# A change to a kernel

A Trainium2 kernel in raw Bass. Each change is traced through the code before it is run; then its result is given, and at the end why.

## The reference

~~~python
import numpy as np
import jax
import jax.numpy as jnp
def _softmax(x, axis=-1):
    return jax.nn.softmax(x, axis=axis)
def _gelu(x):
    return jax.nn.gelu(x, approximate=True)
def _silu(x):
    return jax.nn.silu(x)
def _sigmoid(x):
    return jax.nn.sigmoid(x)
def _layernorm(x, axis=-1, eps=1e-05):
    m = jnp.mean(x, axis=axis, keepdims=True)
    v = jnp.var(x, axis=axis, keepdims=True)
    return (x - m) / jnp.sqrt(v + eps)
def _scatter_add(tgt, idx, src, axis=0):
    return tgt.at[idx].add(src)
def _segment_sum(src, seg, n):
    return jax.ops.segment_sum(src, seg, n)
kernel_name = 'mk_gnn_resnorm_d2_gnn_r8_4d85a6'
def setup_inputs(seed: int=0):
    np.random.seed(seed)
    _w = jnp.asarray
    def _rec_inputs():
        import jax
        import jax.numpy as jnp
        _gk = jax.random.key(seed)
        x = -0.000202 + 1 * jax.random.normal(jax.random.fold_in(_gk, 1), (6250, 128), jnp.float32)
        src = jax.random.randint(jax.random.fold_in(_gk, 2), (200000,), 0, 6250, jnp.int32)
        dst = jax.random.randint(jax.random.fold_in(_gk, 3), (200000,), 0, 6250, jnp.int32)
        _o = jnp.argsort(dst, stable=True)
        src = src[_o]
        dst = dst[_o]
        return (x, src, dst)
    x, src, dst = _rec_inputs()
    def _L0_gnn_setup():
        import jax, jax.numpy as jnp
        import numpy as np
        N = 6250
        E = 200000
        D = 128
        H = 4
        C = D // H
        SLOPE = 0.2
        key = jax.random.key(seed)
        k1, k2, k3, k4 = jax.random.split(key, 4)
        x = jax.random.normal(k1, (N, D), jnp.float32)
        edge_index = jax.random.randint(k2, (2, E), 0, N)
        W = jax.random.normal(k3, (D, D), jnp.float32) * (1.0 / np.sqrt(D))
        att = jax.random.normal(k4, (1, H, 2 * C), jnp.float32) * (1.0 / np.sqrt(2 * C))
        return {'x': x, 'edge_index': edge_index, 'W': W, 'att': att}
    _L0_gnn_all = _L0_gnn_setup()
    _L0_gnn_in = {k: v for k, v in _L0_gnn_all.items() if k in ('W', 'att')}
    del _L0_gnn_all
    def _L1_gnn_setup():
        import jax, jax.numpy as jnp
        import numpy as np
        N = 6250
        E = 100000
        D = 128
        K = 128
        L = 3
        EMB = 128
        EPS = 1e-05
        key = jax.random.key(seed)
        ks = jax.random.split(key, 12)
        s = 0.05
        return {'x': jax.random.normal(ks[0], (N, D), jnp.float32), 'edge_index': jax.random.randint(ks[1], (2, E), 0, N, dtype=jnp.int64), 'linA_w': jax.random.normal(ks[2], (L, K, 2 * D), jnp.float32) * s, 'linA_b': jax.random.normal(ks[3], (L, K), jnp.float32) * s, 'linB_w': jax.random.normal(ks[4], (L, 1, K), jnp.float32) * s, 'linB_b': jax.random.normal(ks[5], (L, 1), jnp.float32) * s, 'lin_w': jax.random.normal(ks[6], (L, D, 2 * D), jnp.float32) * s, 'lin_b': jax.random.normal(ks[7], (L, D), jnp.float32) * s, 'gamma': jnp.ones((L - 1, D), jnp.float32), 'beta': jnp.zeros((L - 1, D), jnp.float32), 'final_w': jax.random.normal(ks[8], (EMB, D), jnp.float32) * s, 'final_b': jax.random.normal(ks[9], (EMB,), jnp.float32) * s}
    _L1_gnn_all = _L1_gnn_setup()
    _L1_gnn_in = {k: v for k, v in _L1_gnn_all.items() if k in ('linA_w', 'linA_b', 'linB_w', 'linB_b', 'lin_w', 'lin_b', 'gamma', 'beta', 'final_w', 'final_b')}
    del _L1_gnn_all
    return {'x': x, 'src': src, 'dst': dst, 'L0_gnn_W': _L0_gnn_in['W'], 'L0_gnn_att': _L0_gnn_in['att'], 'L1_gnn_linA_w': _L1_gnn_in['linA_w'], 'L1_gnn_linA_b': _L1_gnn_in['linA_b'], 'L1_gnn_linB_w': _L1_gnn_in['linB_w'], 'L1_gnn_linB_b': _L1_gnn_in['linB_b'], 'L1_gnn_lin_w': _L1_gnn_in['lin_w'], 'L1_gnn_lin_b': _L1_gnn_in['lin_b'], 'L1_gnn_gamma': _L1_gnn_in['gamma'], 'L1_gnn_beta': _L1_gnn_in['beta'], 'L1_gnn_final_w': _L1_gnn_in['final_w'], 'L1_gnn_final_b': _L1_gnn_in['final_b']}
def reference(x, src, dst, L0_gnn_W, L0_gnn_att, L1_gnn_linA_w, L1_gnn_linA_b, L1_gnn_linB_w, L1_gnn_linB_b, L1_gnn_lin_w, L1_gnn_lin_b, L1_gnn_gamma, L1_gnn_beta, L1_gnn_final_w, L1_gnn_final_b):
    import jax
    import jax.numpy as jnp
    def _L0_gnn_ref(x, edge_index, W, att):
        import jax, jax.numpy as jnp
        import numpy as np
        N = 6250
        E = 200000
        D = 128
        H = 4
        C = D // H
        SLOPE = 0.2
        src = edge_index[0]
        dst = edge_index[1]
        xh = (x @ W).reshape(-1, H, C)
        xi = xh[dst]
        xj = xh[src]
        a_i, a_j = (att[..., :C], att[..., C:])
        alpha = (xi * a_i).sum(-1) + (xj * a_j).sum(-1)
        alpha = jax.nn.leaky_relu(alpha, SLOPE)
        amax = jax.ops.segment_max(alpha, dst, num_segments=N)
        amax = jnp.where(jnp.isfinite(amax), amax, 0.0)
        ex = jnp.exp(alpha - amax[dst])
        denom = jax.ops.segment_sum(ex, dst, num_segments=N)
        alpha = ex / (denom[dst] + 1e-16)
        msg = xj * alpha[..., None]
        out = jax.ops.segment_sum(msg, dst, num_segments=N)
        return out.reshape(-1, H * C)
    def _L1_gnn_ref(x, edge_index, linA_w, linA_b, linB_w, linB_b, lin_w, lin_b, gamma, beta, final_w, final_b):
        import jax, jax.numpy as jnp
        import numpy as np
        N = 6250
        E = 100000
        D = 128
        K = 128
        L = 3
        EMB = 128
        EPS = 1e-05
        src = edge_index[0]
        dst = edge_index[1]
        emb = x
        for l in range(L):
            h = emb
            if l > 0:
                mu = h.mean(axis=0)
                var = h.var(axis=0)
                h = (h - mu) * jax.lax.rsqrt(var + EPS) * gamma[l - 1] + beta[l - 1]
            x_i = h[dst]
            x_j = h[src]
            e = jnp.concatenate([x_i, x_j], axis=1)
            hk = jax.nn.relu(e @ linA_w[l].T + linA_b[l])
            w = jax.nn.sigmoid(hk @ linB_w[l].T + linB_b[l])
            msg = w * x_j
            prop = jax.ops.segment_sum(msg, dst, num_segments=N)
            emb = jax.nn.relu(jnp.concatenate([h, prop], axis=1) @ lin_w[l].T + lin_b[l])
        return emb @ final_w.T + final_b
    edge_index = jnp.stack([src, dst])
    x = _layernorm(x + _L0_gnn_ref(x, edge_index, L0_gnn_W, L0_gnn_att), axis=-1)
    x = _layernorm(x + _L1_gnn_ref(x, edge_index, L1_gnn_linA_w, L1_gnn_linA_b, L1_gnn_linB_w, L1_gnn_linB_b, L1_gnn_lin_w, L1_gnn_lin_b, L1_gnn_gamma, L1_gnn_beta, L1_gnn_final_w, L1_gnn_final_b), axis=-1)
    return x
_drawn_inputs = setup_inputs
def setup_inputs(seed=0):
    import zlib
    import numpy as np
    out = dict(_drawn_inputs(seed))
    spreads = {'L1_gnn_gamma': (1.0, 0.2), 'L1_gnn_beta': (0.0, 0.1)}
    factors = {'L1_gnn_linA_b': 7.428, 'L1_gnn_linB_b': 8.0}
    for name, (base, spread) in spreads.items():
        noise = np.random.default_rng([zlib.crc32(name.encode()), seed]).standard_normal(out[name].shape)
        drawn = base * np.exp(spread * noise) if base else spread * noise
        out[name] = jnp.asarray(drawn.astype(out[name].dtype))
    for name, factor in factors.items():
        out[name] = (out[name] * factor).astype(out[name].dtype)
    return out
~~~

## The kernel

This version passes the check below. Parts that the changes do not touch are left out, as marked.

~~~python
from contextlib import ExitStack, contextmanager
import numpy as np
import concourse.bass as bass
from concourse import mybir
F32 = mybir.dt.float32
I32 = mybir.dt.int32
BF16 = mybir.dt.bfloat16
ALU = mybir.AluOpType
ACT = mybir.ActivationFunctionType
P = 128
T = 4
GE = P * T
W = 32
S = 3
H = 4
U = 8
NB = 128
BU = 5
BL = 2 * BU
# ... lines 20 to 23 left out
BIG = 1e30
C_LP, C_A2, C_A1, C_LH, C_B, C_AB = (P * n for n in range(6))
C_BB, C_LB, C_GA, C_BE = (P * 6 + n for n in range(4))
PW = P * 6 + 4
# ... lines 28 to 32 left out
PREP_MORE = PREP_SRC + 5
PREP_IDX = PREP_MORE + 2 * T
def reached(k0, off, n, done=None):
    if done is not None and not done["ahead"]:
        return False
    return not isinstance(k0, int) or k0 + off >= n
def node_steps(eng, turns, order, per=BU):
    def step(turn, off, new=True):
        for lag, stage in order:
            if reached(turn * per, off, lag) and (new or off < lag):
                stage(turn, off - lag)
    for turn in range(2):
        for off in range(per):
            step(turn, off)
    with eng.Fori(2, turns) as turn:
        for off in range(per):
            step(turn, off)
    for off in range(max(lag for lag, stage in order)):
        step(turns, off, new=False)
class Window:
    def __init__(self, g, node, n, w, q, k):
        self.g, self.node, self.n, self.w, self.q, self.k = g, node, n, w, q, k
def gnn_kernel(nc, x, src, dst, W0, att, linA_w, linA_b, linB_w, linB_b, lin_w, lin_b, gamma, beta, final_w, final_b,
               out):
    N, D = x.shape
    E = src.shape[0]
    L = linA_w.shape[0]
    NBLK = 50
    NP = NB * NBLK
    NF = N // NB
    NR = N - NF * NB
    RS = NR // 16 * 16
# ... lines 65 to 68 left out
    GR = -(-E // GE)
# ... lines 70 to 77 left out
    NT = NBLK // BU
    TB = 3
# ... lines 80 to 82 left out
    SIB = (8, 16, NTB)
    REL_AT, SRC_AT = 4, 7
    TW = 2 * D
    NPAIR = NBLK // 2
    QB = 4
    NQ = -(-NBLK // QB)
# ... lines 89 to 94 stand in the diff
    NA = NP
    AC = max(NA, NBLK * TW // 2)
    C = D // H
    NW = 4 + 3 * L - 2
    IW = N // W + 2
    MAXW = (L + 1) * NG * (N // W)
    PADDST = 16 * N
    T0 = nc.dram_tensor("gat_rows", (NP, TW), F32, kind="Internal").ap()
# ... lines 103 to 109 left out
    with ExitStack() as ctx:
        def sb(name, shape, dt=F32):
            return ctx.enter_context(nc.sbuf_tensor(name, shape, dt))
        def sem(name):
            return ctx.enter_context(nc.semaphore(name))
        PS = [ctx.enter_context(nc.psum_tensor(f"ps{n}", [P, 512], F32)) for n in range(8)]
        xT = sb("xT", [P, NP])
        mh = sb("mh", [P, NA])
        acc = sb("acc", [P, 2, AC])
        hT = mh[:, 0:NP]
# ... lines 120 to 129 left out
        first = per_group[64:65, :]
# ... lines 131 to 138 left out
        G = sb("G", [P, U, T * TW])
        Grows = G[:, :, :].rearrange("p u (t c) -> p u t c", t=T)
        rel16 = G[0:QP, 0, 0:QW // 2].bitcast(BF16)
        ring = sb("ring", [P, 8, GE])
# ... lines 143 to 151 left out
        weighted = sb("weighted", [P, 4, T * D])
        R = weighted[:, 0:2, :]
# ... lines 154 to 172 left out
        flat = ring[:, :, :].rearrange("p a b -> p (a b)")
        def room(lo, width):
            return flat[:, lo:lo + BU * width].rearrange("p (u c) -> p u c", u=BU)
        tbl = flat[:, 0:4 * TB * TW].rearrange("p (u b c) -> p u b c", u=4, b=TB)
        xcols = flat[:, 4 * TB * TW:4 * TB * TW + 2 * TB * NB].rearrange("p (u n) -> p u n", u=2)
        xblk = room(BU * TW, D)
        atile = room(BL * TW, D)
        rows_all = acc[:, :, :].rearrange("p s n -> p (s n)")
# ... lines 181 to 192 stand in the diff
        bmv = sb("bmv", [P, BU, 2])
        bsd = sb("bsd", [P, BU, 1])
        bnm = sb("bnm", [P, BU, 1])
        brs = sb("brs", [P, BU, 1])
        params = sb("params", [P, L, PW])
        scaled = sb("scaled", [P, 4 * D])
        constB = sb("constB", [P, TW])
# ... lines 200 to 208 left out
        dsel = sb("dsel", [P, H])
# ... lines 210 to 213 left out
        ident = sb("ident", [P, P])
# ... lines 215 to 221 left out
        rep4 = sb("rep4", [H, P])
        dh = sb("dh", [P, H])
# ... lines 224 to 229 stand in the diff
        dst_loaded = sem("dst_loaded")
        src_loaded = sem("src_loaded")
# ... lines 232 to 235 left out
        prep = sem("prep")
        weightsT_ps = sem("weightsT_ps")
        weightsT_kept = sem("weightsT_kept")
# ... lines 239 to 246 left out
        x_tail = sem("x_tail")
        acc_cleared = sem("acc_cleared")
        x_in = [sem(f"x_in{n}") for n in range(BU)]
# ... lines 250 to 255 left out
        t1_out = sem("t1_out")
# ... lines 257 to 259 left out
        waited = sem("waited")
# ... lines 261 to 277 left out
        gat = dict(ahead=True, rows=rows_landed, window=window_landed, offsets=offsets_landed, **gat_sems)
# ... lines 279 to 287 left out
        x_free = sem("x_free")
        def one_by_one(sems, w):
# ... lines 290 to 296 stand in the diff
        ln_gat = sem("ln_gat")
        ln_y = sem("ln_y")
        ln_st = sem("ln_st")
        ln_mv = sem("ln_mv")
        ln_sd = sem("ln_sd")
        ln_rs = sem("ln_rs")
# ... lines 303 to 309 stand in the diff
        l_const = sem("l_const")
        l_tab_ps = sem("l_tab_ps")
        l_rows = sem("l_rows")
# ... lines 313 to 334 left out
        def nodes(turn, off, per=BU):
            return bass.ds(turn * (per * NB) + off * NB, NB)
        def spare(off):
            return BU + off % BU % (8 - BU)
        def spare_since(off):
            return next(n for n in range(1, BU + 1) if spare(off - n) == spare(off))
        def blocks(q):
# ... lines 342 to 347 stand in the diff
        def rest(q):
            n = len(blocks(q))
            return flat[:, q % 3 * (QB * D):q % 3 * (QB * D) + n * D].rearrange("p (b d) -> p b d", b=n)
        def pair_bank(j):
            return PS[j % 6]
        def a_bank(q):
            return PS[(NPAIR + q) % 6]
        def lh_bank(c):
            return PS[(NPAIR + NQ + c) % 6]
# ... lines 357 to 383 left out
        def windows_before(eng, q):
            eng.wait_ge(x_total, L + 1)
            return eng.value_load(windows[0:1, bass.ds(q, 1)], min_val=0, max_val=MAXW)
# ... lines 387 to 403 left out
        def _(sp):
# ... lines 405 to 481 left out
            def gat_offsets(k0, off):
                if reached(k0, off, U):
                    sp.wait_ge(gat["selT"], k0 + (off - 4))
                to, of = offsets_of_four(k0, off, P)
# ... lines 486 to 501 left out
            with extra_windows(sp, 0) as at:
                sp.wait_ge(x_free, at.w + (at.q + 1))
                sp.sem_inc(waited, 1)
# ... lines 505 to 523 stand in the diff
                for q in range(NQ):
# ... lines 525 to 531 stand in the diff
                    sp.dma_start(A3[lo * NB:(lo + n) * NB, :].rearrange("(b n) c -> n b c", n=NB),
                                 a3_ring[:, q % A3S, 0:n * S * D].rearrange("n (b c) -> n b c", c=S * D)).then_inc(a_out[q % A3S], 16)
                for u in range(A3S):
                    sp.wait_ge(a_out[u], 16 * (l + 1) * (2 if u < NQ - A3S else 1))
                def offsets(k0, off):
                    if reached(k0, off, U):
                        sp.wait_ge(mp["selT"], km + k0 + (off - 4))
                    to, of = offsets_of_four(k0, off, S * W)
                    sp.dma_start(to, of).then_inc(offs_in[off // 4], 16)
# ... lines 541 to 573 left out
        def _(pool):
# ... lines 575 to 607 left out
            for off in range(U):
                gather(T0, TW, 0, off, 0, None)
            with pool.Fori(1, NG // U - 1) as turn:
                k0 = turn * U
                for off in range(U):
                    gather(T0, TW, k0, off, k0, (gat["R"], k0 + (off - U + 1)))
            for off in range(REST):
# ... lines 615 to 627 stand in the diff
                pool.wait_ge(t1_out, 16 * NQ * (l + 1))
                for off in range(U):
                    gather(T1, TW, 0, off, kl + GR, None)
# ... lines 631 to 639 left out
        def _(act):
            for n in range(BU):
                lo, hi = n * NT, min((n + 1) * NT, NF)
# ... lines 643 to 687 left out
            def gat_pen(k0, off, done=gat):
# ... lines 689 to 691 left out
                nc.scalar.activation(pen[:, off % 2, :], selT16[:, off % 4, :], ACT.Identity, bias=negbig[:, 0:1],
                                     scale=BIG).then_inc(done["pen"], 1)
# ... lines 694 to 730 left out
            def copy_idx_extra(at):
                act.wait_ge(x_free, at.w + (at.q + 1))
                nc.scalar.copy(xidx[:, :], idx_all[:, bass.ds(at.g * T, T)]).then_inc(x_idx, 1)
            with extra_windows(act, 0) as at:
# ... lines 735 to 760 stand in the diff
                for off in range(U - LOOKAHEAD):
                    idx_ahead(l + 1, 0, off, U)
                def a_high(q):
                    act.wait_ge(l_a_ps, l * NQ + q + 1)
                    if q >= A3S:
                        act.wait_ge(a_out[q - A3S], 16 * (2 * l + 1))
                    nc.scalar.copy(split(q, 0), a_split(q)).then_inc(l_ahi, 1)
                def a_middle(q):
                    act.wait_ge(l_arem, l * NQ + q + 1)
                    nc.scalar.copy(split(q, 1), rest(q)).then_inc(l_amid, 1)
# ... lines 771 to 780 left out
                def gate_of(k0, off, done=mp):
                    act.wait_ge(done["logit"], km + k0 + (off + 1))
                    nc.scalar.activation(gate[:, off % 4, :], logit[:, off % 4, :], ACT.Sigmoid,
                                         bias=params[:, l, C_BB:C_BB + 1]).then_inc(done["gate"], 1)
# ... lines 785 to 804 left out
                for c in range(NEM):
                    nc.scalar.activation(hT[:, emb_nodes(c)], acc[:, 0, emb_nodes(c)], ACT.Relu,
                                         bias=lbias[:, :] if l > 0 else params[:, 0, C_LB:C_LB + 1]).then_inc(l_emb, 1)
# ... lines 808 to 810 left out
            def f_scale(turn, off):
# ... lines 812 to 815 left out
                nc.scalar.activation(xblk[0:NB, u, :], PS[u][0:NB, 0:D], ACT.Identity, bias=bnm[0:NB, u, :],
                                     scale=brs[0:NB, u, :]).then_inc(f_out, 1)
# ... lines 818 to 826 left out
        def _(dve):
# ... lines 828 to 885 left out
            for j in filter(by_dve, range(NTB)):
# ... lines 887 to 889 left out
                v.tensor_copy(tbl[:, j % 4, 0:n, D:2 * D].rearrange("n b (w h) -> n b w h", h=H),
                              out_bank(j)[:, :, D:D + H].unsqueeze(2).to_broadcast([NB, n, W, H])).then_inc(tbl_dve, 1)
                v.tensor_copy(tbl[:, j % 4, 0:n, 0:D], out_bank(j)[:, :, 0:D]).then_inc(tbl_dve, 1)
# ... lines 893 to 898 stand in the diff
            v.tensor_copy(counts, more).then_inc(more_copied, 1)
            dve.wait_ge(more_copied, 1)
            v.tensor_reduce(shift[32:33, :], counts, mybir.AxisListType.X, ALU.add).then_inc(more_copied, 1)
            dve.wait_ge(more_copied, 2)
            for q in range(L + 1):
                v.tensor_single_scalar(windows[0:1, q:q + 1], shift[32:33, :], float(q), ALU.mult).then_inc(x_total, 1)
# ... lines 905 to 1027 left out
            def gat_tt(k0, off, done=gat):
# ... lines 1029 to 1038 left out
                v.tensor_tensor(t2[:, 0, :, :], held["run"], e[:, 0:1, :].to_broadcast([P, 2, W]),
                                ALU.mult).then_inc(done["tt"], 1)
            def gat_acc(k0, off, done=gat):
                t2 = tt[:, off % 2, :, :].rearrange("p a (s n) -> p a s n", s=2)
                dve.wait_ge(done["tt"], 2 * k0 + (2 * off + 2))
                v.tensor_tensor(held["run"], t2[:, 0, :, :], t2[:, 1, :, :], ALU.add).then_inc(done["acc"], 1)
            gat_order = ((1, gat_mx), (2, gat_e8s), (2, gat_mnew), (5, gat_tt), (1, gat_mxs), (2, gat_al0), (0,
                gat_selT),
                         (1, gat_ma), (2, gat_dd), (2, gat_al1), (1, gat_hi), (2, gat_mkeep), (2, gat_al2), (1, gat_r1),
                         (0, gat_sel), (2, gat_al3), (1, gat_mid), (5, gat_acc), (1, gat_r2), (3, gat_R), (1, gat_rhs))
            def gat_step(k0, off, stop=U):
# ... lines 1050 to 1056 stand in the diff
            counts = windows_before(dve, 0), windows_before(dve, 1)
            load_bases(0, 0, U)
# ... lines 1059 to 1100 left out
            dve.sem_inc(x_free, 1)
            with extra_windows(dve, 0, counts) as at:
                now, k0 = one_by_one(gat_sems, at.w), GR + at.n
                dve.wait_ge(x_free, at.w + (at.q + 1))
                base[0] = at.node
# ... lines 1106 to 1108 left out
                              gat_al2, gat_al3, gat_mnew, gat_dd, gat_mkeep, gat_R, gat_tt, gat_acc):
                    stage(k0, 0, now)
# ... lines 1111 to 1176 stand in the diff
                    dve.wait_ge(l_bn, done5 + 2)
                    v.tensor_tensor(bn[:, 0:1], mv[:, 3:4], params[:, l - 1, C_GA:C_GA + 1], ALU.mult).then_inc(l_bn, 1)
                    dve.wait_ge(l_bn, done5 + 3)
                    v.tensor_scalar(scaled[:, 0:TW], params[:, l, C_LP:C_LP + TW], bn[:, 0:1], None,
                                    ALU.mult).then_inc(l_w, 1)
                    v.tensor_tensor(mv[:, 2:3], mv[:, 0:1], bn[:, 0:1], ALU.mult).then_inc(l_bn, 1)
                    dve.wait_ge(l_bn, done5 + 4)
                    v.tensor_tensor(bn[:, 1:2], params[:, l - 1, C_BE:C_BE + 1], mv[:, 2:3],
                                    ALU.subtract).then_inc(l_bn, 1)
                    dve.wait_ge(l_bn, done5 + 5)
                    v.tensor_copy(shiftB[:, :], bn[:, 1:2].to_broadcast([P, P])).then_inc(l_shift, 1)
                    v.tensor_scalar(scaled[:, TW:2 * TW], params[:, l, C_A1:C_A1 + TW], bn[:, 0:1], None,
                                    ALU.mult).then_inc(l_w, 1)
                    dve.wait_ge(l_const_ps, l)
                    v.tensor_copy(constB[:, 0:D], PS[7][:, 0:D]).then_inc(l_const, 1)
# ... lines 1192 to 1202 stand in the diff
                    v.tensor_copy(nodeP, pF[:, 5:6]).then_inc(l_consts, 1)
                for q in range(NQ + 1):
                    if q < NQ:
                        if q >= 3:
                            dve.wait_ge(l_alo, l * NQ + q - 2)
                        dve.wait_ge(l_ahi, l * NQ + q + 1)
                        v.tensor_tensor(rest(q), a_split(q), split(q, 0), ALU.subtract).then_inc(l_arem, 1)
                    if q > 0:
                        dve.wait_ge(l_amid, l * NQ + q)
# ... lines 1212 to 1254 left out
                    v.tensor_tensor(run, run, PS[2 + off % 2][:, 0:W], ALU.add).then_inc(done["acc"], 1)
# ... lines 1256 to 1323 left out
        def _(pe):
            mm, tr = nc.tensor.matmul, nc.tensor.transpose
# ... lines 1326 to 1371 left out
            for l in range(L):
                for n, c in enumerate((3 * D, D, 0, 2 * D)):
                    i = tr(PS[1 + l][:, n * D:n * D + D], wraw[:, l, c:c + D], ident[:, :])
# ... lines 1375 to 1381 stand in the diff
                pe.wait_ge(*done["rows"](0, k0, off))
                for t in range(T):
                    i = tr(PS[off % 2][:, P * t:P * t + P], Grows[:, off % U, t, D:2 * D], ident[:, :])
                i.then_inc(done["sjT"], 1)
            def gat_e8(k0, off, done=gat):
# ... lines 1387 to 1428 left out
            for off in range(REST + 4):
                gat_step(LAST, off, REST)
# ... lines 1431 to 1463 stand in the diff
                    mm(pair_bank(j)[:, TW:2 * TW], hT[:, node(2 * j + 1)], w[:, 0:TW], start=True,
                       stop=True).then_inc(l_tab_ps, 1)
                    if l > 0 and j == 0:
                        pe.wait_ge(l_shift, l)
                        mm(PS[7][:, 0:D], shiftB[:, :], params[:, l, C_LP:C_LP + D], start=True, stop=True)
                        mm(PS[7][:, D:TW], shiftB[:, :], params[:, l, C_A2:C_A2 + D], start=True, stop=False)
# ... lines 1470 to 1474 left out
                for q in range(NQ):
                    if q < 6:
                        pe.wait_ge(l_rows, l * NPAIR + NPAIR + q - 5)
# ... lines 1478 to 1484 stand in the diff
                    if c < 6:
# ... lines 1486 to 1492 stand in the diff
                    if reached(k0, off, 2, done):
                        pe.wait_ge(done["hidden"], km + k0 + (off - 1))
                    pe.wait_ge(*done["window"](l + 1, k0, off))
                    pe.wait_ge(done["selT"], km + k0 + (off + 1))
                    for t in range(T):
                        i = mm(PS[off % 2][:, D * t:D * t + D], selT16[0:S * W, off % 4, P * t:P * t + P],
# ... lines 1499 to 1524 left out
            def f_linear(turn, off):
                n, since = turn * BL, spare_since(off)
# ... lines 1527 to 1555 left out
~~~

## The check

Each version is built for the chip and then run in the instruction-level simulator with its race detector on. The run must end, and the outputs must be finite and agree with the reference within bounds. A version can fail by a data race, a semaphore race, a deadlock, NaN or inf, wrong values, a read of memory that it has not written, or a refusal by the build. The simulator fills memory that was never written with NaN and refuses most reads of bytes that still belong to an earlier tile.

## Change 1, to the kernel above

~~~diff
--- before.py
+++ after.py
@@ -89,6 +89,8 @@
     A3S = 8
     LHC = QB * NB
     NLH = -(-NP // LHC)
+    GB = U * T * TW // TW
+    assert GB % QB == 0
     EMC = 2 * CH
     NEM = -(-N // EMC)
     assert TW == 2 * D and A3S < NQ <= 2 * A3S and 2 * TW == LHC == 512 and N % CH == 0
@@ -181,12 +183,13 @@
         a3_ring = acc[:, 1, 0:A3S * QB * S * D // 2].bitcast(BF16).rearrange("p (u w) -> p u w", u=A3S)
         si_all = pen[:, :, :].rearrange("p a b -> p (a b)")[:, 0:NBLK * H].rearrange("p (b h) -> p b h", h=H)
         yblk = atile[:, :, 0:NB]
-        gblk = ring[:, 5:8, :].rearrange("p a b -> p (a b)")[:,
-            0:BU * 2 * NB].rearrange("p (u s n) -> p u s n", u=BU, s=2)
-        xrows = room(0, D)
-        x1rows = room(BU * D, D)
-        grows = R[:, :, :].rearrange("p a c -> p (a c)")[:, 0:BU * D].rearrange("p (u c) -> p u c", u=BU)
-        dens = sb("dens", [P, BU, 2, H])
+        ylines = flat[:, 0:4 * QB * D].rearrange("p (u b c) -> p u b c", u=4, b=QB)
+        x1lines = flat[:, 4 * QB * D:8 * QB * D].rearrange("p (u b c) -> p u b c", u=4, b=QB)
+        xlines = weighted[:, :, :].rearrange("p u (b c) -> p u b c", b=QB)
+        dens4 = sb("dens4", [P, 2, 2, QB * H])
+        bst4 = sb("bst4", [P, QB, 6])
+        bmv4 = sb("bmv4", [P, 2, QB, 2])
+        scale4 = sb("scale4", [P, 2, 3, QB])
         stats = sb("stats", [P, N // CH, 6])
         mv = sb("mv", [P, 4])
         bst = sb("bst", [P, BU, 6])
@@ -224,6 +227,7 @@
         dn = sb("dn", [P, W])
         dhc = sb("dhc", [P, H])
         epsc = sb("epsc", [P, 1])
+        tiny = sb("tiny", [P, 1])
         negbig = sb("negbig", [P, 1])
         bn = sb("bn", [P, 2])
         pads_filled = sem("pads_filled")
@@ -290,7 +294,6 @@
             return dict(ahead=False, rows=lambda stage, k0, off: (x_rows, w * 64 + 64),
                                    window=lambda stage, k0, off: (x_win, w * 32 + 32),
                                    offsets=lambda stage, k0, off: (x_win, w * 32 + 32), **sems)
-        ln_blk = sem("ln_blk")
         ln_numT = sem("ln_numT")
         ln_den = sem("ln_den")
         ln_rden = sem("ln_rden")
@@ -303,7 +306,6 @@
         ln_rows = sem("ln_rows")
         ln_x1T = sem("ln_x1T")
         ln_x1 = sem("ln_x1")
-        ln_h = sem("ln_h")
         l_w = sem("l_w")
         l_shift = sem("l_shift")
         l_const_ps = sem("l_const_ps")
@@ -342,6 +344,22 @@
             return range(QB * q, min(QB * q + QB, NBLK))
         def node(b):
             return slice(b * NB, b * NB + NB)
+        def x_slot(q):
+            return (q + 2) % 4
+        def x_landed(q):
+            return x_in[q % 4], 16 * (q // 4 + 2) + 16 * (q == NQ - 1)
+        def rows_at(b):
+            if b < GB:
+                return G[:, :, :].rearrange("p u c -> p (u c)")[:, b * TW:b * TW + TW]
+            return rows_all[:, (b - GB) * TW:(b - GB) * TW + TW]
+        def rows_of_blocks(l, lo, n):
+            if l > 0:
+                return rows_all[:, lo * TW:(lo + n) * TW]
+            if lo < GB:
+                return G[:, :, :].rearrange("p u c -> p (u c)")[:, lo * TW:(lo + n) * TW]
+            return rows_all[:, (lo - GB) * TW:(lo - GB + n) * TW]
+        def first_pair_bank(j):
+            return PS[6 + j % 2]
         def split(q, part):
             n = len(blocks(q))
             return a3_ring[:, q % A3S, 0:n * S * D].rearrange("p (b s d) -> p b s d", b=n, s=S)[:, :, part, :]
@@ -505,19 +523,25 @@
                 sp.dma_start(relbc, REL[bass.ds(at.g, 1), :].rearrange("o e -> (o e)")
                              .partition_broadcast(P)).then_inc(x_win, 16)
                 sp.dma_start(sm[:, 0, 0, 0:1], SI[bass.ds(at.node * H, W * H), :]).then_inc(x_win, 16)
-            def load_x(turn, off):
-                n, u = turn * BL, off % BU
-                if n + off >= BU:
-                    sp.wait_ge(ln_y, n + (off - BU + 1))
-                rows = NB if n + off < NF else RS
-                if n + off == NF:
-                    sp.dma_start(xrows[RS:NR, u, :], x[NF * NB + RS:N, :]).then_inc(x_tail, 16)
-                    sp.wait_ge(x_tail, 48)
-                first = min(n + off, NF) * NB
-                sp.dma_start(xrows[0:rows, u, :], x[first:first + rows, :]).then_inc(x_in[u], 16)
+            def load_x(q):
+                to = xlines[:, x_slot(q), :, :]
+                if q < NQ - 1:
+                    sp.dma_start(to, x[q * QB * NB:(q + 1) * QB * NB, :].rearrange("(b n) c -> n b c",
+                                                                                n=NB)).then_inc(x_in[q % 4], 16)
+                else:
+                    sp.dma_start(to[0:RS, 0, :], x[NF * NB:NF * NB + RS, :]).then_inc(x_in[q % 4], 16)
+                    sp.dma_start(to[RS:NR, 0, :], x[NF * NB + RS:N, :]).then_inc(x_in[q % 4], 16)
+            sp.wait_ge(weightsT_kept, L + 3)
+            load_x(0)
+            load_x(1)
             sp.wait_ge(gat["acc"], GR)
-            for b in range(NBLK):
-                load_x(b // BL, b % BL)
+            sp.wait_ge(x_free, windows_before(sp, 1) + 1)
+            sp.sem_inc(waited, 1)
+            load_x(2)
+            load_x(3)
+            for q in range(4, NQ):
+                sp.wait_ge(ln_y, q - 3)
+                load_x(q)
             for l in range(L):
                 kl = l * GR
                 km = kl + windows_before(sp, l)
@@ -525,7 +549,7 @@
                     lo, n = QB * q, len(blocks(q))
                     sp.wait_ge(l_rows, l * NPAIR + (lo + n) // 2)
                     sp.dma_start(T1[lo * NB:(lo + n) * NB, :].rearrange("(b n) c -> n b c", n=NB),
-                                 rows_all[:, lo * TW:(lo + n) * TW].rearrange("n (b c) -> n b c", c=TW)).then_inc(t1_out, 16)
+                                 rows_of_blocks(l, lo, n).rearrange("n (b c) -> n b c", c=TW)).then_inc(t1_out, 16)
                 for q in range(NQ):
                     lo, n = QB * q, len(blocks(q))
                     sp.wait_ge(l_alo, l * NQ + q + 1)
@@ -615,13 +639,12 @@
                 gather(T0, TW, LAST, off, LAST, (gat["R"], LAST + (off - U + 1)))
             with extra_windows(pool, 0) as at:
                 gather_extra(T0, at)
-            def ln_residual(turn, off):
-                n, u = turn * BL, off % BU
-                pool.wait_ge(x_in[u], turn * 32 + (16 * (off // BU) + 32))
-                pool.wait_ge(ln_gat, n + (off + 1))
-                nc.gpsimd.tensor_tensor(grows[0:NB, u, :], grows[0:NB, u, :], xrows[0:NB, u, :],
-                    ALU.add).then_inc(ln_y, 1)
-            node_steps(pool, NT // 2, ((5, ln_residual),), BL)
+            for q in range(NQ):
+                n = len(blocks(q))
+                pool.wait_ge(*x_landed(q))
+                pool.wait_ge(ln_gat, q + 1)
+                nc.gpsimd.tensor_tensor(ylines[:, q % 4, 0:n, :], ylines[:, q % 4, 0:n, :], xlines[:, x_slot(q), 0:n, :],
+                                        ALU.add).then_inc(ln_y, 1)
             for l in range(L):
                 kl = l * GR
                 km = kl + windows_before(pool, l)
@@ -735,26 +758,46 @@
                 copy_idx_extra(at)
                 for stage in (gat_pen, gat_exp, gat_den4):
                     stage(GR + at.n, 0, one_by_one(gat_sems, at.w))
-            def ln_block(turn, off):
-                n = turn * BL
-                if reached(n, off, BU):
-                    act.wait_ge(ln_numT, n + (off - BU + 1))
-                nc.scalar.copy(gblk[:, off % BU, :, :], acc[:, :, nodes(turn, off, BL)]).then_inc(ln_blk, 1)
-            def ln_sqrt(turn, off):
-                n, u = turn * BL, off % BU
-                if reached(n, off, BU):
-                    act.wait_ge(ln_rs, n + (off - BU + 1))
-                act.wait_ge(ln_mv, n + (off + 1))
-                nc.scalar.activation(bsd[0:NB, u, :], bmv[0:NB, u, 1:2], ACT.Sqrt, bias=epsc[0:NB,
-                    0:1]).then_inc(ln_sd, 1)
-            def ln_to_x1(turn, off):
-                act.wait_ge(ln_x1T, turn * BL + (off + 1))
-                nc.scalar.copy(xT[:, nodes(turn, off, BL)], PS[spare(off)][:, 0:NB]).then_inc(ln_x1, 1)
-            def ln_to_h(turn, off):
-                nc.scalar.copy(hT[:, nodes(turn, off, BL)], PS[spare(off)][:, 0:NB]).then_inc(ln_h, 1)
+            def ln_dens(q):
+                n = len(blocks(q)) * H
+                if q >= 2:
+                    act.wait_ge(ln_rden, q - 1)
+                act.wait_ge(ln_numT, q + 1)
+                nc.scalar.activation(dens4[:, q % 2, 0, 0:n], PS[2 + q % 2][:, 0:n], ACT.Identity,
+                                     bias=tiny[:, 0:1]).then_inc(ln_den, 1)
+            def ln_sqrt(q):
+                n = len(blocks(q))
+                if q >= 2:
+                    act.wait_ge(ln_rs, 2 * q - 2)
+                act.wait_ge(ln_mv, QB * q + n)
+                nc.scalar.activation(scale4[:, q % 2, 0, 0:n], bmv4[:, q % 2, 0:n, 1], ACT.Sqrt,
+                                     bias=epsc[:, 0:1]).then_inc(ln_sd, 1)
+            def ln_scale(q):
+                if q >= 4:
+                    act.wait_ge(ln_x1T, q - 3)
+                act.wait_ge(ln_rs, 2 * q + 2)
+                for n in range(len(blocks(q))):
+                    nc.scalar.activation(x1lines[:, q % 4, n, :], ylines[:, q % 4, n, :], ACT.Identity,
+                                         bias=scale4[:, q % 2, 2, n:n + 1],
+                                         scale=scale4[:, q % 2, 1, n:n + 1]).then_inc(ln_rows, 1)
+            def ln_to_x1(q):
+                n = len(blocks(q)) * NB
+                act.wait_ge(ln_x1T, q + 1)
+                nc.scalar.copy(xT[:, q * QB * NB:q * QB * NB + n], PS[4 + q % 2][:, 0:n]).then_inc(ln_x1, 1)
             act.wait_ge(weights_loaded, 16 * NW)
+            act.wait_ge(prep, PREP_IDX + 4)
             act.wait_ge(gat["acc"], GR)
-            node_steps(act, NT // 2, ((0, ln_block), (7, ln_sqrt), (10, ln_to_x1), (10, ln_to_h)), BL)
+            for q in range(NQ + 3):
+                if q < NQ:
+                    ln_dens(q)
+                if 0 <= q - 3 < NQ:
+                    ln_to_x1(q - 3)
+                if 0 <= q - 1 < NQ:
+                    ln_sqrt(q - 1)
+                if 0 <= q - 2 < NQ:
+                    ln_scale(q - 2)
+            act.wait_ge(ln_x1, NQ)
+            nc.scalar.copy(hT[:, N:NP], xT[:, N:NP])
             for l in range(L):
                 kl = l * GR
                 km = kl + windows_before(act, l)
@@ -893,6 +936,7 @@
                 v.tensor_copy(si_all[:, TB * j:TB * j + n, :], out_bank(j)[:, :, D + H:TO]).then_inc(tbl_dve, 1)
             v.tensor_scalar(headrep[:, :], blkF, pF[:, 2:3], None, ALU.is_equal).then_inc(prep, 1)
             v.tensor_scalar(rep4[:, :], blkF[0:H, :], pF[0:H, 0:1], None, ALU.is_equal).then_inc(prep, 1)
+            v.memset(tiny[:, :], 1e-16).then_inc(prep, 1)
             v.tensor_scalar(dsel[:, :], iotaF[:, 0:H], float(C), pF[:, 0:1], ALU.mult, ALU.is_equal).then_inc(prep, 1)
             dve.wait_ge(counts_loaded, 32)
             counts = selw[32:33, :, :].rearrange("p a b -> p (a b)")[:, 0:NG]
@@ -1050,7 +1094,7 @@
                 for lag, stage in gat_order:
                     if reached(k0, off, lag) and off - lag < stop:
                         stage(k0, off - lag)
-            dve.wait_ge(prep, PREP_IDX + 3)
+            dve.wait_ge(prep, PREP_IDX + 4)
             dve.wait_ge(rel_stored, 32)
             dve.wait_ge(counts_loaded, 32)
             dve.wait_ge(acc_cleared, 2)
@@ -1111,66 +1155,70 @@
                 dve.wait_ge(now["acc"], k0 + 1)
                 dve.wait_ge(now["mkept"], k0 + 1)
                 dve.sem_inc(x_free, 1)
-            def ln_dens(turn, off):
-                n, u = turn * BL, off % BU
-                dve.wait_ge(ln_numT, n + (off + 1))
-                if reached(n, off, BU):
-                    dve.wait_ge(ln_rden, n + (off - BU + 1))
-                v.tensor_single_scalar(dens[0:NB, u, 0, :], PS[u][0:NB, P:P + H], 1e-16, ALU.add).then_inc(ln_den, 1)
-            def ln_recip(turn, off):
-                n, u = turn * BL, off % BU
-                dve.wait_ge(ln_den, n + (off + 1))
-                if reached(n, off, BU):
-                    dve.wait_ge(ln_gat, n + (off - BU + 1))
-                v.reciprocal(dens[0:NB, u, 1, :], dens[0:NB, u, 0, :]).then_inc(ln_rden, 1)
-            def ln_divide(turn, off):
-                n, u = turn * BL, off % BU
-                dve.wait_ge(ln_rden, n + (off + 1))
-                if reached(n, off, BU):
-                    dve.wait_ge(ln_rows, n + (off - BU + 1))
-                v.tensor_tensor(grows[0:NB, u, :].rearrange("n (h c) -> n h c", h=H),
-                                PS[u][0:NB, 0:D].rearrange("n (h c) -> n h c", h=H),
-                                dens[0:NB, u, 1, :].unsqueeze(2).to_broadcast([NB, H, C]), ALU.mult).then_inc(ln_gat, 1)
-            def ln_stats(turn, off):
-                n, u = turn * BL, off % BU
-                dve.wait_ge(ln_y, n + (off + 1))
-                if reached(n, off, BU):
-                    dve.wait_ge(ln_mv, n + (off - BU + 1))
-                v.bn_stats(bst[0:NB, u, :], grows[0:NB, u, :]).then_inc(ln_st, 1)
-            def ln_mean_var(turn, off):
-                n, u = turn * BL, off % BU
-                dve.wait_ge(ln_st, n + (off + 1))
-                if reached(n, off, BU):
-                    dve.wait_ge(ln_rows, n + (off - BU + 1))
-                dve.sem_inc(waited, 1)
-                v.bn_aggr(bmv[0:NB, u, :], bst[0:NB, u, :]).then_inc(ln_mv, 1)
-            def ln_deviation(turn, off):
-                n, u = turn * BL, off % BU
-                dve.wait_ge(ln_sd, n + (off + 1))
-                if reached(n, off, BU):
-                    dve.wait_ge(ln_rows, n + (off - BU + 1))
-                v.reciprocal(brs[0:NB, u, :], bsd[0:NB, u, :]).then_inc(ln_rs, 1)
-            def ln_scale(turn, off):
-                n, u = turn * BL, off % BU
-                dve.wait_ge(ln_rs, n + (off + 1))
-                if reached(n, off, BU):
-                    dve.wait_ge(ln_x1T, n + (off - BU + 1))
-                v.tensor_scalar(x1rows[0:NB, u, :], grows[0:NB, u, :], bmv[0:NB, u, 0:1], brs[0:NB, u, :],
-                                ALU.subtract, ALU.mult).then_inc(ln_rows, 1)
-            node_steps(dve, NT // 2, ((8, ln_deviation), (6, ln_stats), (9, ln_scale), (2, ln_dens), (7, ln_mean_var),
-                                      (3, ln_recip), (4, ln_divide)), BL)
+            def ln_recip(q):
+                n = len(blocks(q)) * H
+                if q >= 2:
+                    dve.wait_ge(ln_gat, q - 1)
+                dve.wait_ge(ln_den, q + 1)
+                v.reciprocal(dens4[:, q % 2, 1, 0:n], dens4[:, q % 2, 0, 0:n]).then_inc(ln_rden, 1)
+            def ln_divide(q):
+                n = len(blocks(q))
+                if q >= 4:
+                    dve.wait_ge(ln_rows, QB * (q - 3))
+                dve.wait_ge(ln_rden, q + 1)
+                v.tensor_tensor(ylines[:, q % 4, 0:n, :].rearrange("n b (h c) -> n (b h) c", h=H),
+                                PS[q % 2][:, 0:n * D].rearrange("n (g c) -> n g c", c=C),
+                                dens4[:, q % 2, 1, 0:n * H].unsqueeze(2).to_broadcast([NB, n * H, C]),
+                                ALU.mult).then_inc(ln_gat, 1)
+            def ln_stats(q):
+                dve.wait_ge(ln_y, q + 1)
+                if q >= 1:
+                    dve.wait_ge(ln_mv, QB * q)
+                for n in range(len(blocks(q))):
+                    v.bn_stats(bst4[:, n, :], ylines[:, q % 4, n, :]).then_inc(ln_st, 1)
+            def ln_mean_var(q):
+                if q >= 2:
+                    dve.wait_ge(ln_rs, 2 * q - 2)
+                    dve.wait_ge(ln_sd, q - 1)
+                for n in range(len(blocks(q))):
+                    dve.wait_ge(ln_st, QB * q + n + 1)
+                    dve.sem_inc(waited, 1)
+                    v.bn_aggr(bmv4[:, q % 2, n, :], bst4[:, n, :]).then_inc(ln_mv, 1)
+            def ln_deviation(q):
+                n = len(blocks(q))
+                if q >= 2:
+                    dve.wait_ge(ln_rows, QB * (q - 1))
+                dve.wait_ge(ln_sd, q + 1)
+                v.reciprocal(scale4[:, q % 2, 1, 0:n], scale4[:, q % 2, 0, 0:n]).then_inc(ln_rs, 1)
+                dve.wait_ge(ln_rs, 2 * q + 1)
+                v.scalar_tensor_tensor(scale4[:, q % 2, 2, 0:n], bmv4[:, q % 2, 0:n, 0], -1.0, scale4[:, q % 2, 1, 0:n],
+                                       ALU.mult, ALU.mult).then_inc(ln_rs, 1)
+            def first_rows(j):
+                dve.wait_ge(l_tab_ps, j + 1)
+                v.tensor_tensor(rows_of_blocks(0, 2 * j, 2).rearrange("p (b c) -> p b c", b=2),
+                                first_pair_bank(j)[:, :].rearrange("p (b c) -> p b c", b=2),
+                                constB[:, :].unsqueeze(1).to_broadcast([P, 2, TW]), ALU.add).then_inc(l_rows, 1)
             dve.wait_ge(weights_loaded, 16 * NW)
-            dve.wait_ge(weightsT_kept, L + 3)
-            dve.wait_ge(ln_x1, NT * BU)
-            dve.wait_ge(ln_h, NT * BU)
+            v.memset(constB[:, 0:D], 0.0).then_inc(l_const, 1)
+            v.tensor_copy(constB[:, D:TW], params[:, 0, C_AB:C_AB + D]).then_inc(l_const, 1)
+            dve.wait_ge(l_const, 2)
+            for q in range(NQ + 4):
+                if q < NQ:
+                    ln_recip(q)
+                    ln_divide(q)
+                if 0 <= q - 1 < NQ:
+                    ln_stats(q - 1)
+                    ln_mean_var(q - 1)
+                if 0 <= q - 4 < NQ:
+                    for j in range(2 * (q - 4), min(2 * (q - 4) + 2, NPAIR)):
+                        first_rows(j)
+                if 0 <= q - 1 < NQ:
+                    ln_deviation(q - 1)
             for l in range(L):
                 kl = l * GR
                 km = kl + windows_before(dve, l)
                 counts = windows_before(dve, l + 1), windows_before(dve, 1)
-                if l == 0:
-                    v.memset(constB[:, 0:D], 0.0).then_inc(l_const, 1)
-                    v.tensor_copy(constB[:, D:TW], params[:, 0, C_AB:C_AB + D]).then_inc(l_const, 1)
-                else:
+                if l > 0:
                     done5 = 5 * (l - 1)
                     dve.wait_ge(l_sd, l)
                     v.reciprocal(mv[:, 3:4], mv[:, 2:3]).then_inc(l_bn, 1)
@@ -1192,11 +1240,13 @@
                     v.tensor_tensor(constB[:, D:TW], PS[7][:, D:TW], params[:, l, C_AB:C_AB + D], ALU.add).then_inc(l_const, 1)
                     v.tensor_tensor(lbias[:, :], PS[7][:, TW:TW + 1], params[:, l, C_LB:C_LB + 1], ALU.add).then_inc(l_const, 1)
                 dve.wait_ge(l_const, 3 * l + 2)
-                for j in range(NPAIR):
+                for j in range(NPAIR if l > 0 else 0):
                     dve.wait_ge(l_tab_ps, l * NPAIR + j + 1)
                     v.tensor_tensor(rows_all[:, 2 * j * TW:2 * j * TW + 2 * TW].rearrange("p (b c) -> p b c", b=2),
                                     pair_bank(j)[:, :].rearrange("p (b c) -> p b c", b=2),
                                     constB[:, :].unsqueeze(1).to_broadcast([P, 2, TW]), ALU.add).then_inc(l_rows, 1)
+                if l == 0:
+                    dve.wait_ge(l_rows, NPAIR)
                 v.tensor_copy(wP, params[:, l, C_B:C_B + D]).then_inc(l_consts, 1)
                 if l == 0:
                     v.tensor_copy(iotaP, iotaF[:, 0:W]).then_inc(l_consts, 1)
@@ -1375,7 +1425,7 @@
                 i.then_inc(weightsT_ps, 1)
             tr(PS[0][:, 0:D], fwraw, ident[:, :]).then_inc(weightsT_ps, 1)
             pe.wait_ge(weightsT_kept, L + 3)
-            pe.wait_ge(prep, PREP_IDX + 3)
+            pe.wait_ge(prep, PREP_IDX + 4)
             def gat_sjT(k0, off, done=gat):
                 if reached(k0, off, 2, done):
                     pe.wait_ge(done["mx"], k0 + (off - 1))
@@ -1431,33 +1481,49 @@
             with extra_windows(pe, 0) as at:
                 for stage in (gat_sjT, gat_e8, gat_den, gat_nd):
                     stage(GR + at.n, 0, one_by_one(gat_sems, at.w))
-            def ln_turn(turn, off):
-                n, u = turn * BL, off % BU
-                if reached(n, off, BU):
-                    pe.wait_ge(ln_gat, n + (off - BU + 1))
-                pe.wait_ge(ln_blk, n + (off + 1))
-                tr(PS[u][0:NB, 0:D], gblk[:, u, 0, :], ident[:, :])
-                mm(PS[u][0:NB, P:P + H], gblk[:, u, 1, :], dsel[:, :], start=True, stop=True).then_inc(ln_numT, 1)
-            def ln_back(turn, off):
-                n, u = turn * BL, off % BU
-                since = spare_since(off)
-                if reached(n, off, since):
-                    pe.wait_ge(ln_x1, n + (off - since + 1))
-                    pe.wait_ge(ln_h, n + (off - since + 1))
-                pe.wait_ge(ln_rows, n + (off + 1))
-                tr(PS[spare(off)][:, 0:NB], x1rows[0:NB, u, :], ident[0:NB, 0:NB]).then_inc(ln_x1T, 1)
-            node_steps(pe, NT // 2, ((9, ln_back), (1, ln_turn)), BL)
-            pe.wait_ge(ln_h, NBLK)
+            def ln_turn(q):
+                if q >= 2:
+                    pe.wait_ge(ln_gat, q - 1)
+                    pe.wait_ge(ln_den, q - 1)
+                for n, b in enumerate(blocks(q)):
+                    tr(PS[q % 2][:, D * n:D * n + D], acc[:, 0, node(b)], ident[:, :])
+                for n, b in enumerate(blocks(q)):
+                    i = mm(PS[2 + q % 2][:, H * n:H * n + H], acc[:, 1, node(b)], dsel[:, :], start=True, stop=True)
+                i.then_inc(ln_numT, 1)
+            def ln_back(q):
+                if q >= 2:
+                    pe.wait_ge(ln_x1, q - 1)
+                pe.wait_ge(ln_rows, QB * q + len(blocks(q)))
+                for n in range(len(blocks(q))):
+                    i = tr(PS[4 + q % 2][:, NB * n:NB * n + NB], x1lines[:, q % 4, n, :], ident[:, :])
+                i.then_inc(ln_x1T, 1)
+            def first_table(j):
+                w = params[:, 0, C_LP:C_LP + TW]
+                if j >= 2:
+                    pe.wait_ge(l_rows, j - 1)
+                pe.wait_ge(ln_x1, j // 2 + 1)
+                mm(first_pair_bank(j)[:, 0:TW], xT[:, node(2 * j)], w, start=True, stop=True)
+                mm(first_pair_bank(j)[:, TW:2 * TW], xT[:, node(2 * j + 1)], w, start=True, stop=True).then_inc(l_tab_ps, 1)
+            pe.wait_ge(gat["acc"], GR)
+            for q in range(NQ + 4):
+                if q < NQ:
+                    ln_turn(q)
+                if 0 <= q - 3 < NQ:
+                    ln_back(q - 3)
+                if 0 <= q - 4 < NQ:
+                    for j in range(2 * (q - 4), min(2 * (q - 4) + 2, NPAIR)):
+                        first_table(j)
             for l in range(L):
                 kl = l * GR
                 km = kl + windows_before(pe, l)
                 w = scaled[:, :] if l > 0 else params[:, 0, C_LP:C_LP + 4 * D]
+                below = hT if l > 0 else xT
                 if l > 0:
                     pe.wait_ge(l_emb, NEM * (l - 1) + 4)
                     for n in range(8):
                         mm(PS[5][:, :], ident[:, :], params[:, 0, C_LP:C_LP + 4 * D], start=True, stop=True)
                     pe.wait_ge(l_w, 2 * l - 1)
-                for j in range(NPAIR):
+                for j in range(NPAIR if l > 0 else 0):
                     if j >= 6:
                         pe.wait_ge(l_rows, l * NPAIR + j - 5)
                     mm(pair_bank(j)[:, 0:TW], hT[:, node(2 * j)], w[:, 0:TW], start=True, stop=True)
@@ -1478,7 +1544,7 @@
                     else:
                         pe.wait_ge(l_arem, l * NQ + q - 5)
                     for n, b in enumerate(blocks(q)):
-                        i = mm(a_bank(q)[:, D * n:D * n + D], hT[:, node(b)], w[:, C_A1:C_A1 + D], start=True, stop=True)
+                        i = mm(a_bank(q)[:, D * n:D * n + D], below[:, node(b)], w[:, C_A1:C_A1 + D], start=True, stop=True)
                     i.then_inc(l_a_ps, 1)
                 for c in range(NLH):
                     at = lh_nodes(c)
@@ -1486,7 +1552,7 @@
                         pe.wait_ge(l_arem, l * NQ + NQ + c - 5)
                     else:
                         pe.wait_ge(l_init, l * NLH + c - 5)
-                    mm(lh_bank(c)[:, 0:at.stop - at.start], w[:, C_LH:C_LH + D], hT[:, at], start=True,
+                    mm(lh_bank(c)[:, 0:at.stop - at.start], w[:, C_LH:C_LH + D], below[:, at], start=True,
                        stop=True).then_inc(l_lh_ps, 1)
                 pe.wait_ge(l_init, NLH * (l + 1))
                 def mp_hk(k0, off, done=mp):
~~~

### Trace

1. Hunks in order.
   - Constants: GB = U*T*TW//TW = 8*4 = 32, with GB % QB asserted.
   - Views: `ylines` is flat 0:2048 and `x1lines` is flat 2048:4096 (the whole ring). `xlines` is all of `weighted`. New tensors are `dens4`, `bst4`, `bmv4`, `scale4`, `tiny`.
   - Semaphores `ln_blk` and `ln_h` go.
   - Helpers: `x_slot`, `x_landed`, `rows_of_blocks` (T1 rows of layer 0 in G, then acc), `first_pair_bank` (PS 6, 7).
   - SP loads x in groups of four blocks, two of them early, and T1 is stored from the new places.
   - Pool adds x per group.
   - ACT gets dens, sqrt, scale, to_x1 and a pad copy into hT.
   - DVE gets `tiny` with one more `prep` increment, then recip, divide, stats, mean_var, deviation, first_rows.
   - PE gets turn, back, first_table; layer 0 reads `below` = xT.

2. Sizes. NBLK = 50 and QB = 4 give NQ = 13; group 12 has blocks 48 and 49. N = 6250, NF = 48, NR = 106, RS = 96. Both line views hold 4*4*128 = 2048 columns of a 4096-column ring, so they end exactly at the edge. Added SBUF is a few hundred bytes per partition; the total cannot be formed from the printed lines.

3. Is the extra `prep` increment counted everywhere? It falls between `rep4` and `dsel`, so the end moves from PREP_IDX+3 to +4. The DVE and PE waits both move, and ACT gains `act.wait_ge(prep, PREP_IDX + 4)` before its first read of `tiny`. No printed wait on the old end value remains.

4. x loads. The base of `x_in` is 16: the old first wait was 32 as well. q=0 waits 32, q=4 waits 48, q=8 waits 64. For q=12 the formula gives 16*5+16 = 96, and the two partial DMAs lift 64 to 96. Group 4 is loaded after `ln_y` >= 1, which follows Pool's wait of 32 on `x_in[0]`, so no wait can be met by a later load.

5. Which bytes do the loads hit? Groups 0 and 1 take slots 2 and 3 of `weighted`. R is `weighted[:, 0:2, :]`, so these are outside it. The wait on `weightsT_kept` covers whatever weight staging lay there; views of slots 2 and 3 may stand in left-out lines. Groups 2 and 3 take R's bytes, after `gat["acc"]` >= GR and `x_free` >= windows + 1, so every step that used R has finished. Slot reuse: group q replaces q-4, and `ln_y` >= q-3 says Pool has read it.

6. Does group 12 read unwritten x? Its slot is (12+2)%4 = 2. Only rows 0:106 of block 48 land, yet Pool adds `0:n` with n=2. The remaining bytes hold group 8's rows, written and finite. They affect only nodes 6250 to 6399, which are pads.

7. PSUM handoff. `ln_turn(2)` rewrites PS[0] and PS[2] after `ln_gat` >= 1 and `ln_den` >= 1: the DVE read of PS[0] and the ACT read of PS[2] for q=0 are complete. `ln_back(2)` rewrites PS[4] after `ln_x1` >= 1. `first_table(2)` rewrites PS[6] after `l_rows` >= 1. For the first trips, PE's `gat["acc"]` wait places the attention phase's bank reads earlier. The four denominator matmuls use start=True on disjoint columns and never accumulate, so a cleared has-written bit costs nothing.

8. Small tiles, at q=2. `ln_dens(2)` writes dens4[0,0] after `ln_rden` >= 1; `ln_recip(2)` writes the other half after `ln_gat` >= 1. `ln_mean_var(2)` waits `ln_rs` >= 2 and `ln_sd` >= 1, both readers of bmv4[:, 0]. `ln_sqrt(2)` waits `ln_rs` >= 2. `ln_deviation(2)` waits `ln_rows` >= 4, so ACT has scaled group 0. The second write to scale4 waits `2*q + 1`, which the Trainium skill's warning on same-engine reads after writes on VectorE requires. bst4 is single, and `ln_mv` >= QB*q covers it. ylines at q=4 waits `ln_rows` >= 4; x1lines at q=4 waits `ln_x1T` >= 1. All hold.

9. Deadlock? Iteration q on DVE ends with deviation(q-1), needing ACT's sqrt(q-1) in ACT iteration q. That needs dens(q), to_x1(q-3) and mean_var(q-1), the last earlier in the same DVE iteration. to_x1(q-3) needs PE back(q-3) in PE iteration q, which needs scale(q-3) from ACT iteration q-1. first_rows(q-4) needs table(q-4), after back(q-3) in PE iteration q, and `ln_x1` >= q-3 from ACT iteration q-1; scale(q-3) needs deviation(q-3) from DVE iteration q-2. Every edge goes back an iteration or earlier within one, so no cycle appears.

10. Last trips. At q=15 PE does back(12), waiting `ln_rows` >= 50; ACT's scale total is 12*4+2 = 50. At q=16 j runs over range(24, 25); `ln_x1` >= 13 is the full count, and `l_rows` ends at 25.

11. Do the rows of layer 0 overwrite live data? Blocks 0 to 31 go to G; DVE, after `l_tab_ps`, follows every attention read. Blocks 32 to 49 go to acc columns 0:4608. The first, j=16, falls at q=12; table(8) follows ln_turn(12) on PE, and ln_turn(8) read block 35 long before. Hence no unread numerator is lost. SP's store for q=7 ends at block 31, q=8 begins in acc, so no DMA straddles. Pool's T1 gathers into G wait `t1_out` for all 13 stores.

12. Layer 0 continues on banks (25+q)%6. The waits on `l_rows` of 20 and more no longer name those banks' readers. PE has itself waited `ln_x1` >= 13 in first_table(24); that follows x1T(12), rows, y, gat and den of every group. Banks 0 to 5 are therefore free before `a_bank(0)`. The same wait covers reads of xT as `below`.

13. Removed waits. `weightsT_kept` on DVE: its earliest new read is C_AB, after `weights_loaded`; the matmul weights reach DVE through PE, which waited. `l_const` counts 2 for layer 0 as before.

14. The pad copy `nc.scalar.copy(hT[:, N:NP], xT[:, N:NP])` has no increment. Its source is covered by `ln_x1` >= NQ. Its reader is PE in layer 1, after `l_emb` increments by later ACT instructions. The Trainium skill gives ScalarE a strict FIFO queue, so these later completions stand after the copy. The real columns of hT are written by the layer's Relu before any read; layer 0 reads no hT in the printed lines.

15. Values. -mean*rstd as bias and rstd as scale equal (y-mean)*rstd. The denominator still gains 1e-16. A printed wait closes every transfer found. The riskiest new access is the early x load into slots 2 and 3 of `weighted`, closed by `sp.wait_ge(weightsT_kept, L + 3)`; after it comes the copy without an increment. The forecast is a pass, with residual doubt in the hidden views.

Verdict before the run: it passes the check (chance of passing: 77 in 100).

### Result

The version passed the check.

## Why change 1 passed

A near version produced NaN or inf:

~~~text
NonfiniteError: bst has 44 nonfinite elements, 5.729166666666666%
~~~

From that version to this one:

~~~diff
--- before.py
+++ after.py
@@ -797,4 +797,6 @@
                 if 0 <= q - 2 < NQ:
                     ln_scale(q - 2)
+            act.wait_ge(ln_x1, NQ)
+            nc.scalar.copy(hT[:, N:NP], xT[:, N:NP])
             for l in range(L):
                 kl = l * GR
~~~

The easiest place to break was the pad range of `hT`, columns 6250 to 6399. In the kernel before the change, `ln_to_h` copied every block, pads included. The change removes it and lets layer 0 read `xT` through `below`. The per-layer Relu writes only `emb_nodes(c)` over `NEM = -(-N // EMC)` chunks, and `emb_nodes`, which is not printed, stops at N, not NP. So only `nc.scalar.copy(hT[:, N:NP], xT[:, N:NP])` now fills the pads, after `act.wait_ge(ln_x1, NQ)` has made its source complete.

The near version differs by exactly those two lines. Its message names `bst`, the tile of the final normalization. 44 is 5.729…% of 768, one [128, 6] block, and 44 = 22 * 2. Block 48 has `NR` = 106 real rows, so 22 pad rows remain, which fits two bad statistics in each.

`hT` is a view of `mh`, so the pads kept what the attention phase left there. Likely that was finite but huge and its squares overflowed, since two of six values are bad. The fill of `mh` and the body of `f_linear` are not printed. The deciding rule comes from the code: each column of a whole-block read must hold values that stay finite down to the last normalization.

On a chip. No chip run of this version is shown, and a pass in the simulator leaves that open.

The trace in hindsight. The forecast was right. Step 14 decided it: it named the pad copy, its source wait and the Relu on the real columns. It was thin, though: it treated the copy as a question of order, giving "Its reader is PE in layer 1", and did not ask what the pads would hold without it or follow them to `bst`. Its completion claim rests on the strict FIFO queue that the Trainium skill states. Step 5 rested on hidden views of `weighted`, and step 7 on `gat["acc"]` covering bank reads, without treating the extra windows; their ordering is partly left out. The pass settles both only for the simulator, and only on the paths that this run executed.

To carry over. When a change removes a whole-block copy because its real columns are rewritten later, check who still writes the pad columns before whole-block reads, down to the last normalization.
